# A change to a kernel

A Trainium2 kernel in raw Bass. Each change is traced through the code before it is run; then its result is given, and at the end why.

## The inputs

From the reference program:

~~~python
kernel_name = 'mk_flamingo_gated_d1_seqx_r8_60bf08'
~~~

The reference program's inputs, by name, type and shape:

~~~text
x: float32 [8, 128, 512]
ctx_4096: float32 [8, 128, 512]
g_xattn: float32 [1]
g_ffn: float32 [1]
L0_xattn_Wq: float32 [4096, 512]
L0_xattn_Wk: float32 [1024, 512]
L0_xattn_Wv: float32 [1024, 512]
L0_xattn_Wd: float32 [512, 4096]
L0_ffn_gate_q: int32 [1792, 512]
L0_ffn_gate_absmax: float32 [14336]
L0_ffn_up_q: int32 [1792, 512]
L0_ffn_up_absmax: float32 [14336]
L0_ffn_down_q: int32 [512, 1792]
L0_ffn_down_absmax: float32 [14336]
~~~

## The kernel

This version passes the check below. Parts that the changes do not touch are left out, as marked.

~~~python
from contextlib import ExitStack
import concourse.bass as bass
from concourse import mybir
ALU = mybir.AluOpType
ACT = mybir.ActivationFunctionType
F32 = mybir.dt.float32
F32R = mybir.dt.float32r
I32 = mybir.dt.int32
AX_X = mybir.AxisListType.X
P = 128
B, S, D = 8, 128, 512
TOK = B * S
HALF = TOK // 2
KT = D // P
NG, NE = 8, 4
M = 1792
MT = M // P
SCALE = float(P) ** -0.5
EPS = 1e-5
MASKED = -3.0e38
# ... lines 21 to 44 stand in the diff
    (10, 11): (0.0918029248714447, -0.029296472668647766),
    (12, 13): (0.12190712988376617, -0.16882582008838654),
# ... lines 47 to 49 left out
    (4, 5): (0.09966793656349182, 0.014562436379492283),
    (6, 7): (0.09105003625154495, 0.0),
# ... lines 52 to 69 stand in the diff
            return (on or stack).enter_context(nc.sbuf_tensor(name, shape, dt))
        def sem(name):
            return stack.enter_context(nc.semaphore(name))
        banks = [stack.enter_context(nc.psum_tensor(f"bank{i}", [P, D], F32)) for i in range(8)]
        proj_ps, s_ps, t_ps, o_ps, y_ps = banks[0:2], banks[2:4], banks[4], banks[5], banks[6:8]
# ... lines 75 to 88 left out
        line_at = sb("line_at", [P, 16])
        attn = ExitStack()
# ... lines 91 to 102 stand in the diff
        bias = [sb(f"bias{i}", [P, NE], F32, attn) for i in range(2)]
        rsum = [sb(f"rsum{i}", [P, NE], F32, attn) for i in range(2)]
        rinv = [sb(f"rinv{i}", [P, NE], F32, attn) for i in range(2)]
        q_raw = sb("q_raw", [P, CH], I32, attn)
        absmax = sb("absmax", [P, CH], F32, attn)
        q_c = [sb(f"q_c{i}", [P, CH], F32, attn) for i in range(2)]
# ... lines 109 to 112 left out
        pt_hi = sb("pt_hi", [P, NE, P], F32R, attn)
        pt_lo = sb("pt_lo", [P, NE, P], F32R, attn)
# ... lines 115 to 130 left out
        w_in = [sem(f"w_in{i}") for i in range(2)]
# ... lines 132 to 140 left out
        w_hi_done, w_split = sem("w_hi_done"), sem("w_split")
        proj_done, proj_hi, proj_split = sem("proj_done"), sem("proj_hi"), sem("proj_split")
# ... lines 143 to 145 left out
        o_done, ot_hi_done, ot_split = sem("o_done"), sem("ot_hi_done"), sem("ot_split")
        y_done, y_added = sem("y_done"), sem("y_added")
# ... lines 148 to 153 left out
        def f32(ap):
            return ap.bitcast(F32)
        def flat(tile):
            return tile[:, :, :].rearrange("p a b -> p (a b)")
        def flat4(tile):
            return tile[:, :, :, :].rearrange("p a k m -> p (a k m)")
        def h_cols(j, t=None):
            at, n = (j * TOK, TOK) if t is None else (j * TOK + t * HALF, HALF)
            return h[:, :, :].rearrange("p j t -> p (j t)")[:, bass.ds(at, n)]
        def wq(w, kt, e):
            at = e // 2 * W_QH + (kt * 2 + e % 2) * P
            return w[:, at:at + P]
# ... lines 166 to 197 stand in the diff
            if done:
                dve.wait_ge(y_added, (NG - 1) * B + b + 1)
# ... lines 200 to 202 left out
            dve.wait_ge(stats_done, done + b + 1)
            nc.vector.bn_aggr(mv[:, b, :], stats[:, b, :]).then_inc(mv_done, 1)
            dve.wait_ge(mv_done, done + b + 1)
            nc.vector.tensor_scalar(eps_var[:, b:b + 1], mv[:, b, 1:2], EPS, None, ALU.add).then_inc(eps_done, 1)
        def ln_power(pool, done, b):
            pool.wait_ge(eps_done, done + b + 1)
            nc.gpsimd.tensor_tensor(rstd[:, b:b + 1], eps_var[:, b:b + 1], minus_half[:, b:b + 1], ALU.pow).then_inc(rstd_done, 1)
        def ln_norm(dve, done, b):
            dve.wait_ge(rstd_done, done + b + 1)
            wait_past(dve, ln_turned, done + b - 1)
            nc.vector.tensor_scalar(xn[b % 2][:, :], xs[:, b, :], mv[:, b, 0:1], rstd[:, b:b + 1],
                                    ALU.subtract, ALU.mult).then_inc(xn_done, 1)
        def ln_turn(pe, done, b):
            pe.wait_ge(xn_done, done + b + 1)
            wait_past(pe, ln_split, done + b - 1)
            for k in range(KT):
                mm = nc.tensor.transpose(ln_bank(done, b)[:, k * P:(k + 1) * P], xn[b % 2][:, k * P:(k + 1) * P], ident[:, :])
            mm.then_inc(ln_turned, 1)
        def ln_high(act, done, b):
            act.wait_ge(ln_turned, done + b + 1)
            nc.scalar.activation(ln_hi[:, :, b * P:(b + 1) * P], ln_bank(done, b)[:, :].rearrange("p (k t) -> p k t", k=KT),
                                 ACT.Copy).then_inc(ln_hi_done, 1)
        def ln_low(dve, done, b):
            dve.wait_ge(ln_hi_done, done + b + 1)
            at = slice(b * P, (b + 1) * P)
            nc.vector.tensor_tensor(ln_lo[:, :, at], ln_bank(done, b)[:, :].rearrange("p (k t) -> p k t", k=KT),
                                    f32(ln_hi[:, :, at]), ALU.subtract).then_inc(ln_split, 1)
        block = stack.enter_context(nc.Block())
        @block.sync
        def _(sp):
# ... lines 233 to 236 left out
            for k in range(KT):
                sp.dma_start(ctx_raw[:, k, :], ctx_t[k * P:(k + 1) * P, :]).then_inc(ctx_in[k], 16)
            for b in range(4, B):
                load_x(b)
            sp.dma_start(gate_raw[:, :], gates.partition_broadcast(P)).then_inc(gates_in, 16)
            def load_q(c):
                wait_past(sp, qc_done, c)
                sp.dma_start(q_raw[:, :], ff_q[:, bass.ds(c * CH, CH)]).then_inc(q_in, 16)
            def load_absmax(c):
                for i in range(2):
                    sp.dma_start(absmax[64 * i:64 * (i + 1), :],
                                 ff_absmax[i, bass.ds(c * CH, CH)].partition_broadcast(64)).then_inc(absmax_in, 16)
            def store(c):
                sp.wait_ge(w_scaled, c + 1)
                sp.dma_start(ff_w[:, bass.ds(c * CH, CH)], w_out[:, :]).then_inc(w_stored, 16)
# ... lines 252 to 259 left out
            def load_gu(j, i, free):
                if free:
                    sp.wait_ge(gu_split, j - 1)
                sp.dma_start(gu_raw[i][:, :], ff_w[:, bass.ds(j * FF_J, 2 * D)]).then_inc(gu_in[i], 16)
            def load_dn(j, i, free):
# ... lines 265 to 271 stand in the diff
            for c in range(CHUNKS - 3, CHUNKS):
                store(c)
# ... lines 274 to 277 left out
            sp.wait_ge(w_stored, 16 * CHUNKS)
# ... lines 279 to 284 left out
            for b in range(B):
                sp.wait_ge(fin_done, b + 1)
                sp.dma_start(out[b], xs[:, b, :]).then_inc(out_done, 16)
# ... lines 288 to 307 stand in the diff
                                        ALU.mult).then_inc(norm_done, 1)
            def scale(c, i, ahead):
                pool.wait_ge(qc_done, c + (1 + ahead))
                pool.wait_ge(absmax_in, (c + 1) * 32)
                wait_past(pool, w_stored, c * 16)
                pool.wait_ge(env_done, c + 1)
                nc.gpsimd.tensor_tensor(w_out[:, :], line[i][8, 9][:, :], absmax[:, :], ALU.mult).then_inc(w_scaled, 1)
            def chunk(c, i):
                if isinstance(c, int) and c < 2:
                    pool.wait_ge(qc_done, c + 1)
                else:
                    scale(c - 2, i, 2)
# ... lines 320 to 346 stand in the diff
            pool.wait_ge(ident_zero, 1)
            nc.gpsimd.affine_select(out=ident[:, :], in_=ident[:, :], compare_op=ALU.not_equal, fill=1.0, base=0,
# ... lines 349 to 352 left out
            pool.wait_ge(half_set, 1)
# ... lines 354 to 380 stand in the diff
            with pool.Fori(0, MT // 2) as jj:
                for i in range(2):
# ... lines 383 to 402 stand in the diff
                    ins = nc.scalar.activation(prob[i][:, e, :], prob[i][:, e, :], ACT.Exp, bias=bias[i][:, e:e + 1],
                                               scale=SCALE, accum_out=rsum[i][:, e:e + 1])
                ins.then_inc(exp_done, 1)
            def pt_high(n):
                act.wait_ge(t_done, n + 1)
                nc.scalar.activation(flat(pt_hi), t_ps[:, :], ACT.Copy).then_inc(pt_hi_done, 1)
            def ot_high(n):
                act.wait_ge(o_done, n + 1)
                nc.scalar.activation(flat(ot_hi), o_ps[:, :], ACT.Copy).then_inc(ot_hi_done, 1)
            def chunk(c, i):
                act.wait_ge(qc_done, c + 1)
                wait_past(act, w_scaled, c - 1)
                for key in ACT_LINES:
# ... lines 416 to 442 stand in the diff
                ln_high(act, 0, b)
            first_piece(1)
            for b in range(2, 4):
                ln_high(act, 0, b)
            first_piece(2)
            for k in range(KT):
# ... lines 449 to 477 stand in the diff
                    wait_past(act, h_done, 2 * j + (t - 1))
                    nc.scalar.activation(silu[t][:, :], g_ps[i][t][:, :], ACT.Silu).then_inc(silu_done, 1)
            def down_parts(jj, i):
# ... lines 481 to 483 left out
                nc.scalar.activation(dn_hi[i][:, :], dn_raw[i][:, :], ACT.Copy).then_inc(dn_hi_done, 1)
                if isinstance(jj, int):
                    act.wait_ge(h_done, 2 * j + 2)
                nc.scalar.activation(h_hi[i][:, :], h_cols(j), ACT.Copy).then_inc(hh_done, 1)
# ... lines 488 to 497 left out
            with act.Fori(1, MT // 2) as jj:
                for i in range(2):
# ... lines 500 to 508 stand in the diff
                nc.vector.tensor_tensor(prob[i][:, :, :], s_ps[i][:, :].rearrange("p (e k) -> p e k", e=NE),
                                        mask[:, :].unsqueeze(1).to_broadcast([P, NE, P]), ALU.add).then_inc(s_masked, 1)
                dve.wait_ge(s_masked, n + 1)
                nc.vector.tensor_reduce(bias[i][:, :], prob[i][:, :, :], AX_X, ALU.max).then_inc(max_done, 1)
                dve.wait_ge(max_done, n + 1)
                nc.vector.tensor_scalar(bias[i][:, :], bias[i][:, :], -SCALE, None, ALU.mult).then_inc(bias_done, 1)
            def rinvs(n, i):
                dve.wait_ge(exp_done, n + 1)
                nc.vector.reciprocal(rinv[i][:, :], rsum[i][:, :]).then_inc(rinv_done, 1)
            def pt_low(n):
                dve.wait_ge(pt_hi_done, n + 1)
                nc.vector.tensor_tensor(flat(pt_lo), t_ps[:, :], f32(flat(pt_hi)), ALU.subtract).then_inc(pt_split, 1)
            def ot_low(n):
                dve.wait_ge(ot_hi_done, n + 1)
                nc.vector.tensor_tensor(flat(ot_lo), o_ps[:, :], f32(flat(ot_hi)), ALU.subtract).then_inc(ot_split, 1)
            def add_y(n, b):
                dve.wait_ge(y_done, n + 1)
                nc.vector.scalar_tensor_tensor(xs[:, b, :], y_ps[b % 2][:, :], gate[:, 0:1], xs[:, b, :],
                                               ALU.mult, ALU.add).then_inc(y_added, 1)
            def codes(c, i):
                dve.wait_ge(q_in, (c + 1) * 16)
                nc.vector.tensor_scalar(q_c[i][:, :], q_raw[:, :], -7.0, None, ALU.add).then_inc(qc_done, 1)
            def envelope(c, i, steps):
# ... lines 532 to 545 left out
                nc.vector.scalar_tensor_tensor(low[:, :], q_c[i][:, :], LINE[6, 7][0], low[:, :],
# ... lines 547 to 584 stand in the diff
                if b < B:
                    ln_stats(dve, 0, b)
                if 1 <= b <= B:
                    ln_norm(dve, 0, b - 1)
                if b >= 2:
                    ln_low(dve, 0, b - 2)
            for b in range(3):
                first_ln(b)
            first_piece(0)
            first_ln(3)
            first_piece(1)
            first_ln(4)
            first_piece(2)
# ... lines 598 to 621 stand in the diff
                    j = jj * 2 + i
# ... lines 623 to 627 left out
            with dve.Fori(0, MT // 2) as jj:
                for i in range(2):
                    j = jj * 2 + i
                    dve.wait_ge(hh_done, j + 1)
                    nc.vector.tensor_tensor(h_lo[i][:, :], h_cols(j), f32(h_hi[i][:, :]), ALU.subtract).then_inc(h_split, 1)
# ... lines 633 to 637 left out
        def _(pe):
            def product(dst, terms):
                for i, (a_hi, a_lo, b_hi, b_lo) in enumerate(terms):
                    nc.tensor.matmul(dst, a_hi, b_lo, start=(i == 0), stop=False)
# ... lines 642 to 665 stand in the diff
                at = slice(b % 2 * P, (b % 2 + 1) * P)
                keys = slice(b * P, (b + 1) * P)
                for e in range(NE):
# ... lines 669 to 718 stand in the diff
            pe.wait_ge(ln_split, 2)
            for i in range(PROJ_AHEAD):
                if i == 2:
# ... lines 722 to 739 stand in the diff
                                                      for k in range(KT)]).then_inc((g_done, u_done)[a], 1)
# ... lines 741 to 747 left out
            pe.wait_ge(ln_split, LN_T + B // 2)
# ... lines 749 to 752 left out
            pe.wait_ge(ln_split, LN_T + B)
# ... lines 754 to 760 left out
            def down(jj, first, last):
                for i in range(2):
# ... lines 763 to 765 left out
                    for b in range(B):
# ... lines 767 to 769 left out
                        mm = nc.tensor.matmul(banks[b][:, :], h_hi[i][:, toks], dn_hi[i][:, :], start=False, stop=(last and i == 1))
                        if last and i == 1:
                            mm.then_inc(fin_ready, 1)
                    if not (last and i == 1):
                        mm.then_inc(down_done, 1)
            down(0, True, False)
            with pe.Fori(1, MT // 2 - 1) as jj:
                down(jj, False, False)
            down(MT // 2 - 1, False, True)
_INS = ['x', 'ctx_4096', 'g_xattn', 'g_ffn', 'L0_xattn_Wq', 'L0_xattn_Wk', 'L0_xattn_Wv', 'L0_xattn_Wd',
        'L0_ffn_gate_q', 'L0_ffn_gate_absmax', 'L0_ffn_up_q', 'L0_ffn_up_absmax', 'L0_ffn_down_q', 'L0_ffn_down_absmax']
# ... lines 781 to 787 stand in the diff
    down = L0_ffn_down_q.reshape(D, MT, P).transpose(2, 1, 0)
    gu_absmax = [a.reshape(MT, P, KT, 2).transpose(3, 0, 2, 1).reshape(2, MT, D) for a in (L0_ffn_gate_absmax, L0_ffn_up_absmax)]
    down_absmax = L0_ffn_down_absmax.reshape(D, MT, 2).transpose(2, 1, 0)
    return {
# ... lines 792 to 798 stand in the diff
def kernel(**inputs):
# ... lines 800 to 809 left out
~~~

## The check

Each version is built for the chip and then run in the instruction-level simulator with its race detector on. The run must end, and the outputs must be finite and agree with the reference within bounds. A version can fail by a data race, a semaphore race, a deadlock, NaN or inf, wrong values, a read of memory that it has not written, or a refusal by the build. The simulator fills memory that was never written with NaN and refuses most reads of bytes that still belong to an earlier tile. The race detector takes semaphore waits and drains, with what follows from them, as order. Queue order serves between TensorE's matmuls and transposes, except in the row-tile case below; on another engine it does not order a compute instruction's write after an earlier compute instruction's read, whatever the distance. It also counts as data races, when nothing orders them, two engines on one PSUM bank and 32-partition quadrant, reads included; two matmuls from different row tiles of one tiling mode into one bank and quadrant; and two Pool instructions in which different Q7 cores both read or both write the same 16 partitions, the cores being counted from each operand's start partition. A wait on an engine's compute instruction covers its earlier compute instructions. Most reads of SBUF or PSUM bytes last written under another tensor's name are refused, padding included.

## Change 1, to the kernel above

~~~diff
--- before.py
+++ after.py
@@ -21,24 +21,28 @@
 W_QH = KT * 2 * P
 W_K = KT * P
 W_D = NE * D
-W_G = 2 * W_QH + 2 * W_K + W_D
-PIECE_COLS = ((W_G - W_D, W_D // 2), (W_G - W_D // 2, W_D // 2), (2 * W_QH, W_K), (2 * W_QH + W_K, W_K), (0, W_QH), (W_QH, W_QH))
-PIECES, PIECES_AHEAD = 6, 4
-PIECE = W_D // 2
-FIRST_PIECES = (4, 5, 2, 3)
-PIECES_AT = {2: (0, 1), 3: (2,), 4: (3,), 5: (4,), 6: (5,)}
+W_G = 2 * W_QH + W_K + W_D
+W_V = KT * 2 * P
+PIECE_COLS = {"q0": (0, W_QH), "q1": (W_QH, W_QH), "k": (2 * W_QH, W_K), "d0": (W_G - W_D, W_D // 2), "d1": (W_G - W_D // 2, W_D // 2),
+              "v0": (W_G, W_V // 2), "v1": (W_G + W_V // 2, W_V // 2)}
+PIECE = W_QH
 FF_J = 3 * D
 FF = MT * FF_J
 CHUNKS = NG * B
 CH = FF // CHUNKS
+TURN, TURNS = 2 * B, NG // 2
 T_LAG, O_LAG, Y_LAG, TURN_LAG = 1, 2, 3, 5
 LN_T = B
-TILES = (("q", 1, 0), ("k", 1), ("q", 1, 1), ("v", 1), ("q", 2, 0), ("v", 2), ("q", 2, 1), ("v", 3), ("q", 3, 0), ("q", 3, 1),
-         ("k", 0), ("q", 0, 0), ("q", 0, 1), ("v", 0))
-TILES_AT = ((0, 1), (2, 3), (4, 5), (6, 7), (8,), (9, 10), (11,), (12, 13))
-PROJ, PROJ_AHEAD = len(TILES), 4
-PROJ_OWN = PROJ - PROJ_AHEAD
-FIRST_TILES = (11, 12, 10, 13)
+TILES = ((0, "q0", 1), (0, "k", 1), (1, "q1", 1), (1, "v", 2), (2, "q0", 2), (3, "q1", 2), (3, "v", 3), (4, "q0", 3),
+         (5, "q1", 3), (5, "k", 0), (6, "q0", 0), (7, "q1", 0),
+         (8, "q0", 1), (8, "k", 1), (9, "q1", 1), (10, "q0", 2), (11, "q1", 2), (12, "q0", 3),
+         (13, "q1", 3), (13, "k", 0), (14, "q0", 0), (14, "v", 0), (15, "q1", 0), (15, "v", 1))
+PROJ, PROJ_AHEAD = len(TILES), 5
+FIRST_TILES = (20, 22, 19, 21, 23)
+PIECES = ((2, "d0"), (2, "d1"), (3, "k"), (5, "q0"), (6, "q1"),
+          (10, "d0"), (10, "d1"), (11, "k"), (12, "v0"), (12, "v1"), (13, "q0"), (14, "q1"))
+PIECES_AHEAD = 5
+FIRST_PIECES = (10, 11, 7, 8, 9)
 PAIR = 2 * P
 LINE = {
     (8, 9): (0.08134990185499191, -0.001769605907611549),
@@ -52,18 +56,23 @@
 }
 ACT_LINES = ((8, 9), (14, 15), (0, 1), (10, 11))
 POOL_LINES = ((2, 3), (4, 5), (12, 13))
-def tile_no(*tile):
-    return TILES.index(tile)
-def slot_tiles(b, last):
-    return tuple(n for n in (TILES_AT[b] if b < B else ()) if n < PROJ_OWN or not last)
-def second_tile(g, b, last):
-    if b == 0:
-        return () if isinstance(g, int) and g == 0 else tuple(n - PROJ for n in TILES_AT[-1][1:])
-    return slot_tiles(b - 1, last)[1:]
+def latest(things, slot, name, *more):
+    found = [n for n, (at, *what) in enumerate(things) if what == [name, *more]]
+    return max([n for n in found if things[n][0] < slot], default=found[-1] - len(things))
+def slot_things(things, s, ahead, last):
+    return tuple(n for n, thing in enumerate(things) if thing[0] == s and (n < len(things) - ahead or not last))
+def slot_tiles(s, last):
+    return slot_things(TILES, s, PROJ_AHEAD, last)
+def slot_pieces(s, last):
+    return slot_things(PIECES, s, PIECES_AHEAD, last)
+def second_tile(turn, s, last):
+    if s == 0:
+        return () if isinstance(turn, int) and turn == 0 else tuple(n - PROJ for n in slot_tiles(TURN - 1, False)[1:])
+    return slot_tiles(s - 1, last)[1:]
 def wait_past(engine, semaphore, count):
     if not isinstance(count, int) or count > 0:
         engine.wait_ge(semaphore, count)
-def flamingo(nc, x, ctx_t, gates, w_groups, ff_q, ff_absmax, out):
+def flamingo(nc, x, ctx_t, gates, w_groups, w_v, ff_q, ff_absmax, out):
     ff_w = nc.dram_tensor("ff_dequantised", (P, FF), F32, kind="Internal").ap()
     with ExitStack() as stack:
         def sb(name, shape, dt=F32, on=None):
@@ -91,12 +100,12 @@
         ctx_hi = sb("ctx_hi", [P, KT, TOK], F32R, attn)
         ctx_lo = sb("ctx_lo", [P, KT, TOK], F32R, attn)
         w_raw = [sb(f"w_raw{i}", [P, PIECE], F32, attn) for i in range(2)]
-        w_hi = sb("w_hi", [P, W_G], F32R, attn)
-        w_lo = sb("w_lo", [P, W_G], F32R, attn)
+        w_hi = sb("w_hi", [P, W_G + W_V], F32R, attn)
+        w_lo = sb("w_lo", [P, W_G + W_V], F32R, attn)
         k_hi = sb("k_hi", [P, TOK], F32R, attn)
         k_lo = sb("k_lo", [P, TOK], F32R, attn)
-        v_hi = sb("v_hi", [P, B, P], F32R, attn)
-        v_lo = sb("v_lo", [P, B, P], F32R, attn)
+        v_hi = sb("v_hi", [P, B, 2, P], F32R, attn)
+        v_lo = sb("v_lo", [P, B, 2, P], F32R, attn)
         q_hi = sb("q_hi", [P, 2, NE, PAIR], F32R, attn)
         q_lo = sb("q_lo", [P, 2, NE, PAIR], F32R, attn)
         prob = [sb(f"prob{i}", [P, NE, P], F32, attn) for i in range(2)]
@@ -166,32 +175,34 @@
         def wk(w, kt):
             return w[:, 2 * W_QH + kt * P:2 * W_QH + (kt + 1) * P]
         def wv(w, kt):
-            return w[:, 2 * W_QH + W_K + kt * P:2 * W_QH + W_K + (kt + 1) * P]
+            return w[:, W_G + kt * PAIR:W_G + (kt + 1) * PAIR]
         def wd(w, e):
             at = W_G - W_D + e * D
             return w[:, at:at + D]
-        def proj_src(n, bank):
-            return bank[:, 0:PAIR] if TILES[n][0] == "v" else bank[:, :]
         def proj_dst(n, v, k, q):
-            kind, at = TILES[n][:2]
-            if kind == "v":
-                return v[:, at * 2:(at + 1) * 2, :].rearrange("p b d -> p (b d)")
-            if kind == "k":
+            _, name, at = TILES[n]
+            if name == "v":
+                return v[:, at * 2:(at + 1) * 2, :, :].rearrange("p b g d -> p (b g d)")
+            if name == "k":
                 return k[:, at * HALF:(at + 1) * HALF]
-            heads = TILES[n][2] * 2
+            heads = int(name[1]) * 2
             return q[:, at % 2, heads:heads + 2, :].rearrange("p e t -> p (e t)")
-        def made(g, n):
-            return g * PROJ + (PROJ_AHEAD + n)
-        def nproj(g, n):
-            return g * PROJ + (PROJ_AHEAD + n + 1)
-        def npiece(g, p):
-            return g * PIECES + (PIECES_AHEAD + p + 1)
-        def piece(p, raw, w):
-            at, n = PIECE_COLS[p]
-            return raw[p % 2][:, 0:n], w[:, at:at + n]
-        def batch_of(g, b, lag):
-            n = g * B + (b - lag)
-            return None if isinstance(n, int) and not 0 <= n < NG * B else n
+        def made(turn, n):
+            return turn * PROJ + (PROJ_AHEAD + n)
+        def proj_bank(n):
+            return proj_ps[(PROJ_AHEAD + n) % 2]
+        def nproj(turn, n):
+            return turn * PROJ + (PROJ_AHEAD + n + 1)
+        def npiece(turn, p):
+            return turn * len(PIECES) + (PIECES_AHEAD + p + 1)
+        def piece(p, w):
+            at, n = PIECE_COLS[PIECES[p][1]]
+            return w[:, at:at + n]
+        def piece_raw(p, i):
+            return w_raw[i][:, 0:PIECE_COLS[PIECES[p][1]][1]]
+        def before(turn, s, lag):
+            n = turn * TURN + (s - lag)
+            return (None if isinstance(n, int) and not 0 <= n < NG * B else n), (s - lag) % B
         def ln_bank(done, b):
             return (proj_ps if done else y_ps)[b % 2]
         def ln_stats(dve, done, b):
@@ -265,7 +276,7 @@
                 if free:
                     sp.wait_ge(dn_split, j - 1)
                 sp.dma_start(dn_raw[i][:, :], ff_w[:, bass.ds(j * FF_J + 2 * D, D)]).then_inc(dn_in[i], 16)
-            sp.wait_ge(proj_done, nproj(NG - 1, tile_no("v", 3)))
+            sp.wait_ge(proj_done, nproj(TURNS - 1, latest(TILES, TURN, "k", 1)))
             sp.wait_ge(w_stored, 16 * (CHUNKS - 3))
             for i in range(2):
                 load_gu(i, i, False)
@@ -288,20 +299,27 @@
             sp.wait_ge(out_done, 16 * B)
         @block.gpsimd
         def _(pool):
-            def load_w(g, p):
-                at, n = PIECE_COLS[p]
-                of = g if p < 2 else g + 1
-                pool.dma_start(w_raw[p % 2][:, 0:n], w_groups[of, :, at:at + n]).then_inc(w_in[p % 2], 16)
-            def low_w(g, p):
-                raw, lo = piece(p, w_raw, w_lo)
-                pool.wait_ge(w_hi_done, npiece(g, p))
-                nc.gpsimd.tensor_tensor(lo, raw, f32(piece(p, w_raw, w_hi)[1]), ALU.subtract).then_inc(w_split, 1)
-            def next_w(g, pieces):
+            def load_w(turn, p, i):
+                slot, name = PIECES[p]
+                if name[0] == "v":
+                    half = int(name[1]) * (W_V // 2)
+                    src = w_v[turn + 1, :, half:half + W_V // 2]
+                else:
+                    at, n = PIECE_COLS[name]
+                    src = w_groups[turn * 2 + (slot // B + (name[0] != "d")), :, at:at + n]
+                pool.dma_start(piece_raw(p, i), src).then_inc(w_in[i], 16)
+            def low_w(turn, p):
+                pool.wait_ge(w_hi_done, npiece(turn, p))
+                nc.gpsimd.tensor_tensor(piece(p, w_lo), piece_raw(p, (PIECES_AHEAD + p) % 2), f32(piece(p, w_hi)),
+                                        ALU.subtract).then_inc(w_split, 1)
+            def next_w(turn, pieces, last):
                 for p in pieces:
-                    low_w(g, p)
+                    low_w(turn, p)
                 for p in pieces:
-                    pool.wait_ge(w_split, npiece(g, p))
-                    load_w(g + (p + 2) // PIECES, (p + 2) % PIECES)
+                    if last and p + 2 >= len(PIECES) - PIECES_AHEAD:
+                        continue
+                    pool.wait_ge(w_split, npiece(turn, p))
+                    load_w(turn + (p + 2) // len(PIECES), (p + 2) % len(PIECES), (PIECES_AHEAD + p) % 2)
             def norm(n, i):
                 pool.wait_ge(rinv_done, n + 1)
                 nc.gpsimd.tensor_tensor(prob[i][:, :, :], prob[i][:, :, :], rinv[i][:, :].unsqueeze(2).to_broadcast([P, NE, P]),
@@ -320,27 +338,24 @@
                 for key in POOL_LINES:
                     a, o = LINE[key]
                     nc.gpsimd.tensor_scalar(line[i][key][:, :], q_c[i][:, :], a, o, ALU.mult, ALU.add).then_inc(pool_lines, 1)
-            def slot(g, b, last):
-                if b < B:
-                    chunk(g * B + b, b % 2)
-                    norm(g * B + b, b % 2)
-                elif b < B + 2:
-                    scale(g * B + b - 2, b % 2, 0)
-                if not last:
-                    next_w(g, PIECES_AT.get(b, ()))
-                elif b == Y_LAG - 1:
-                    for p in PIECES_AT[b]:
-                        low_w(g, p)
-                if last and 0 <= b - Y_LAG < B:
-                    ln_power(pool, LN_T, b - Y_LAG)
+            def slot(turn, s, last):
+                n, b = before(turn, s, 0)
+                if s < TURN:
+                    chunk(n, b % 2)
+                    norm(n, b % 2)
+                elif s < TURN + 2:
+                    scale(turn * TURN + s - 2, b % 2, 0)
+                next_w(turn, slot_pieces(s, last), last)
+                if last and s - Y_LAG >= B:
+                    ln_power(pool, LN_T, s - Y_LAG - B)
             def low_gu(j, i):
                 pool.wait_ge(gu_hi_done, j + 1)
                 nc.gpsimd.tensor_tensor(flat4(gu_lo[i]), gu_raw[i][:, :], f32(flat4(gu_hi[i])), ALU.subtract).then_inc(gu_split, 1)
             def low_dn(j, i):
                 pool.wait_ge(dn_hi_done, j + 1)
                 nc.gpsimd.tensor_tensor(dn_lo[i][:, :], dn_raw[i][:, :], f32(dn_hi[i][:, :]), ALU.subtract).then_inc(dn_split, 1)
-            load_w(-1, FIRST_PIECES[0])
-            load_w(-1, FIRST_PIECES[1])
+            load_w(-1, FIRST_PIECES[0], 0)
+            load_w(-1, FIRST_PIECES[1], 1)
             nc.gpsimd.memset(ident[:, :], 0.0).then_inc(ident_zero, 1)
             nc.gpsimd.memset(mask[:, :], 0.0).then_inc(mask_zero, 1)
             nc.gpsimd.memset(minus_half[:, :], -0.5).then_inc(half_set, 1)
@@ -354,27 +369,30 @@
             for b in range(3):
                 ln_power(pool, 0, b)
             pool.wait_ge(w_split, 1)
-            load_w(-1, FIRST_PIECES[2])
+            load_w(-1, FIRST_PIECES[2], 0)
             ln_power(pool, 0, 3)
             pool.wait_ge(w_split, 2)
-            load_w(-1, FIRST_PIECES[3])
+            load_w(-1, FIRST_PIECES[3], 1)
+            pool.wait_ge(w_split, 3)
+            load_w(-1, FIRST_PIECES[4], 0)
             for k in range(0, KT, 2):
                 pool.wait_ge(ctx_hi_done, k + 1)
                 nc.gpsimd.tensor_tensor(ctx_lo[:, k, :], ctx_raw[:, k, :], f32(ctx_hi[:, k, :]), ALU.subtract).then_inc(ctx_split, 1)
             for b in range(4, B):
                 ln_power(pool, 0, b)
-            for i in range(2):
-                pool.wait_ge(w_split, i + 3)
-                load_w(0, i)
-            for b in range(B):
-                slot(0, b, False)
-            with pool.Fori(1, NG - 1) as g:
-                for b in range(B):
-                    slot(g, b, False)
-            for b in range(B + Y_LAG):
-                slot(NG - 1, b, True)
-                if b >= B + 1:
-                    low_gu(b - B - 1, b - B - 1)
+            pool.wait_ge(w_split, 4)
+            load_w(0, 0, 1)
+            pool.wait_ge(w_split, 5)
+            load_w(0, 1, 0)
+            for s in range(TURN):
+                slot(0, s, False)
+            with pool.Fori(1, TURNS - 1) as turn:
+                for s in range(TURN):
+                    slot(turn, s, False)
+            for s in range(TURN + Y_LAG):
+                slot(TURNS - 1, s, True)
+                if s >= TURN + 1:
+                    low_gu(s - TURN - 1, s - TURN - 1)
             with pool.Fori(1, MT // 2) as jj:
                 for i in range(2):
                     low_gu(jj * 2 + i, i)
@@ -383,20 +401,21 @@
                     low_dn(jj * 2 + i, i)
         @block.scalar
         def _(act):
-            def high_part(p):
-                raw, hi = piece(p, w_raw, w_hi)
-                nc.scalar.activation(hi, raw, ACT.Copy).then_inc(w_hi_done, 1)
-            def high_w(g, p):
-                act.wait_ge(w_in[p % 2], g * (PIECES // 2 * 16) + (p // 2 + PIECES_AHEAD // 2 + 1) * 16 )
-                if p < 2:
-                    wait_past(act, y_done, g * B)
+            def high_part(p, i):
+                nc.scalar.activation(piece(p, w_hi), piece_raw(p, i), ACT.Copy).then_inc(w_hi_done, 1)
+            def high_w(turn, p):
+                slot, name = PIECES[p]
+                nth = PIECES_AHEAD + p
+                act.wait_ge(w_in[nth % 2], turn * (len(PIECES) // 2 * 16) + (nth // 2 + 1) * 16)
+                if name[0] == "d":
+                    wait_past(act, y_done, turn * TURN + slot // B * B)
                 else:
-                    used = {2: ("k", 1), 3: ("v", 3), 4: ("q", 3, 0), 5: ("q", 3, 1)}[p]
-                    act.wait_ge(proj_done, nproj(g, tile_no(*used)))
-                high_part(p)
-            def proj_high(done, n, i):
+                    user = ("v", 3) if name[0] == "v" else (name, 3 if name[0] == "q" else 1)
+                    wait_past(act, proj_done, nproj(turn, latest(TILES, slot, *user)))
+                high_part(p, nth % 2)
+            def proj_high(done, n, bank):
                 act.wait_ge(proj_done, done + 1)
-                nc.scalar.activation(proj_dst(n, v_hi, k_hi, q_hi), proj_src(n, proj_ps[i]), ACT.Copy).then_inc(proj_hi, 1)
+                nc.scalar.activation(proj_dst(n, v_hi, k_hi, q_hi), bank[:, :], ACT.Copy).then_inc(proj_hi, 1)
             def exps(n, i):
                 act.wait_ge(bias_done, n + 1)
                 for e in range(NE):
@@ -416,27 +435,31 @@
                     fn = ACT.Relu if key == (8, 9) else ACT.Identity
                     nc.scalar.activation(line[i][key][:, :], q_c[i][:, :], fn, bias=line_at[:, key[0]:key[0] + 1],
                                          scale=LINE[key][0]).then_inc(act_lines, 1)
-            def slot(g, b, last):
-                for n in second_tile(g, b, last):
-                    proj_high(made(g, n), n, n % 2)
-                if b < B:
-                    exps(g * B + b, b % 2)
-                if (n := batch_of(g, b, O_LAG)) is not None:
+            def slot(turn, s, last):
+                for n in second_tile(turn, s, last):
+                    proj_high(made(turn, n), n, proj_bank(n))
+                if s < TURN:
+                    n, b = before(turn, s, 0)
+                    exps(n, b % 2)
+                n, _ = before(turn, s, O_LAG)
+                if n is not None:
                     ot_high(n)
-                if (n := batch_of(g, b, T_LAG)) is not None:
+                n, _ = before(turn, s, T_LAG)
+                if n is not None:
                     pt_high(n)
-                for p in PIECES_AT.get(b, ()):
-                    if p < 2 or not last:
-                        high_w(g, p)
-                if b < B:
-                    chunk(g * B + b, b % 2)
-                for n in slot_tiles(b, last)[:1]:
-                    proj_high(made(g, n), n, n % 2)
-                if last and 0 <= b - TURN_LAG < B:
-                    ln_high(act, LN_T, b - TURN_LAG)
+                for p in slot_pieces(s, last):
+                    high_w(turn, p)
+                if s < TURN:
+                    chunk(turn * TURN + s, s % 2)
+                for n in slot_tiles(s, last)[:1]:
+                    proj_high(made(turn, n), n, proj_bank(n))
+                if last and s - TURN_LAG >= B:
+                    ln_high(act, LN_T, s - TURN_LAG - B)
             def first_piece(i):
                 act.wait_ge(w_in[i % 2], (i // 2 + 1) * 16)
-                high_part(FIRST_PIECES[i])
+                high_part(FIRST_PIECES[i], i % 2)
+            def first_tile(i):
+                proj_high(i, FIRST_TILES[i], proj_ps[i % 2])
             act.wait_ge(line_at_set, len(ACT_LINES))
             first_piece(0)
             for b in range(2):
@@ -449,29 +472,30 @@
                 act.wait_ge(ctx_in[k], 16)
                 nc.scalar.activation(ctx_hi[:, k, :], ctx_raw[:, k, :], ACT.Copy).then_inc(ctx_hi_done, 1)
                 if k < 2:
-                    proj_high(k, FIRST_TILES[k], k)
+                    first_tile(k)
             first_piece(3)
+            first_piece(4)
             for b in range(4, 6):
                 ln_high(act, 0, b)
-            for i in range(2):
-                proj_high(2 + i, FIRST_TILES[2 + i], i)
+            for i in range(2, PROJ_AHEAD):
+                first_tile(i)
             for b in range(6, B):
                 ln_high(act, 0, b)
             act.wait_ge(gates_in, 16)
             nc.scalar.activation(gate[:, :], gate_raw[:, :], ACT.Tanh).then_inc(gate_done, 1)
-            for b in range(B):
-                slot(0, b, False)
-            with act.Fori(1, NG - 1) as g:
-                for b in range(B):
-                    slot(g, b, False)
+            for s in range(TURN):
+                slot(0, s, False)
+            with act.Fori(1, TURNS - 1) as turn:
+                for s in range(TURN):
+                    slot(turn, s, False)
             def high_gu(j, i, pair):
                 act.wait_ge(gu_in[i], (pair + 1) * 16)
                 wait_past(act, u_done, 2 * (j - 1))
                 nc.scalar.activation(flat4(gu_hi[i]), gu_raw[i][:, :], ACT.Copy).then_inc(gu_hi_done, 1)
-            for b in range(B + TURN_LAG):
-                slot(NG - 1, b, True)
-                if B <= b < B + 2:
-                    high_gu(b - B, b - B, 0)
+            for s in range(TURN + TURN_LAG):
+                slot(TURNS - 1, s, True)
+                if TURN <= s < TURN + 2:
+                    high_gu(s - TURN, s - TURN, 0)
             def silus(j, i):
                 for t in range(2):
                     act.wait_ge(g_done, 2 * j + (t + 1))
@@ -500,9 +524,9 @@
                     down_parts(jj, i)
         @block.vector
         def _(dve):
-            def proj_low(done, n, i):
+            def proj_low(done, n, bank):
                 dve.wait_ge(proj_hi, done + 1)
-                nc.vector.tensor_tensor(proj_dst(n, v_lo, k_lo, q_lo), proj_src(n, proj_ps[i]),
+                nc.vector.tensor_tensor(proj_dst(n, v_lo, k_lo, q_lo), bank[:, :],
                                         f32(proj_dst(n, v_hi, k_hi, q_hi)), ALU.subtract).then_inc(proj_split, 1)
             def softmax(n, i):
                 dve.wait_ge(s_done, n + 1)
@@ -547,38 +571,45 @@
                                                ALU.mult, ALU.min).then_inc(env_step, 1)
                 dve.wait_ge(env_step, c * 6 + 6)
                 nc.vector.scalar_tensor_tensor(up[:, :], low[:, :], 0.0, up[:, :], ALU.min, ALU.add).then_inc(env_done, 1)
-            def slot(g, b, last):
-                if b < B:
-                    softmax(g * B + b, b % 2)
-                for n in second_tile(g, b, last):
-                    proj_low(made(g, n), n, n % 2)
-                env = batch_of(g, b, 1) if b <= B else None
-                if env is not None:
-                    envelope(env, (b - 1) % 2, "first")
-                if (n := batch_of(g, b, Y_LAG)) is not None:
-                    add_y(n, (b - Y_LAG) % B)
-                if b < B:
-                    rinvs(g * B + b, b % 2)
-                if (n := batch_of(g, b, O_LAG)) is not None:
+            def slot(turn, s, last):
+                if s < TURN:
+                    n, b = before(turn, s, 0)
+                    softmax(n, b % 2)
+                for n in second_tile(turn, s, last):
+                    proj_low(made(turn, n), n, proj_bank(n))
+                chunk, i = before(turn, s, 1) if s <= TURN else (None, 0)
+                if chunk is not None:
+                    envelope(chunk, i % 2, "first")
+                n, b = before(turn, s, Y_LAG)
+                if n is not None:
+                    add_y(n, b)
+                if s < TURN:
+                    n, b = before(turn, s, 0)
+                    rinvs(n, b % 2)
+                n, _ = before(turn, s, O_LAG)
+                if n is not None:
                     ot_low(n)
-                if (n := batch_of(g, b, T_LAG)) is not None:
+                n, _ = before(turn, s, T_LAG)
+                if n is not None:
                     pt_low(n)
-                if last and 0 <= b - Y_LAG < B:
-                    ln_stats(dve, LN_T, b - Y_LAG)
-                if last and 0 <= b - Y_LAG - 1 < B:
-                    ln_norm(dve, LN_T, b - Y_LAG - 1)
-                if env is not None:
-                    envelope(env, (b - 1) % 2, "rest")
-                if b < (B - 1 if last else B):
-                    codes(g * B + b + 1, (b + 1) % 2)
-                for n in slot_tiles(b, last)[:1]:
-                    proj_low(made(g, n), n, n % 2)
-                if last and 0 <= b - TURN_LAG < B:
-                    ln_low(dve, LN_T, b - TURN_LAG)
+                if last and B + Y_LAG <= s < TURN + Y_LAG:
+                    ln_stats(dve, LN_T, s - Y_LAG - B)
+                if last and B + Y_LAG + 1 <= s < TURN + Y_LAG + 1:
+                    ln_norm(dve, LN_T, s - Y_LAG - 1 - B)
+                if chunk is not None:
+                    envelope(chunk, i % 2, "rest")
+                if s < (TURN - 1 if last else TURN):
+                    codes(turn * TURN + (s + 1), (s + 1) % 2)
+                for n in slot_tiles(s, last)[:1]:
+                    proj_low(made(turn, n), n, proj_bank(n))
+                if last and s - TURN_LAG >= B:
+                    ln_low(dve, LN_T, s - TURN_LAG - B)
             def first_piece(i):
-                raw, lo = piece(FIRST_PIECES[i], w_raw, w_lo)
                 dve.wait_ge(w_hi_done, i + 1)
-                nc.vector.tensor_tensor(lo, raw, f32(piece(FIRST_PIECES[i], w_raw, w_hi)[1]), ALU.subtract).then_inc(w_split, 1)
+                nc.vector.tensor_tensor(piece(FIRST_PIECES[i], w_lo), piece_raw(FIRST_PIECES[i], i % 2),
+                                        f32(piece(FIRST_PIECES[i], w_hi)), ALU.subtract).then_inc(w_split, 1)
+            def first_tile(i):
+                proj_low(i, FIRST_TILES[i], proj_ps[i % 2])
             for key in ACT_LINES:
                 nc.vector.memset(line_at[:, key[0]:key[0] + 1], LINE[key][1]).then_inc(line_at_set, 1)
             def first_ln(b):
@@ -598,24 +629,25 @@
             for k in range(1, KT, 2):
                 dve.wait_ge(ctx_hi_done, k + 1)
                 nc.vector.tensor_tensor(ctx_lo[:, k, :], ctx_raw[:, k, :], f32(ctx_hi[:, k, :]), ALU.subtract).then_inc(ctx_split, 1)
-                proj_low(k // 2, FIRST_TILES[k // 2], k // 2)
+                first_tile(k // 2)
             first_piece(3)
+            first_piece(4)
             for b in range(5, 8):
                 first_ln(b)
-            for i in range(2):
-                proj_low(2 + i, FIRST_TILES[2 + i], i)
+            for i in range(2, PROJ_AHEAD):
+                first_tile(i)
             for b in range(8, B + 2):
                 first_ln(b)
             codes(0, 0)
             dve.wait_ge(gate_done, 1)
             dve.wait_ge(mask_done, 1)
-            for b in range(B):
-                slot(0, b, False)
-            with dve.Fori(1, NG - 1) as g:
-                for b in range(B):
-                    slot(g, b, False)
-            for b in range(B + TURN_LAG):
-                slot(NG - 1, b, True)
+            for s in range(TURN):
+                slot(0, s, False)
+            with dve.Fori(1, TURNS - 1) as turn:
+                for s in range(TURN):
+                    slot(turn, s, False)
+            for s in range(TURN + TURN_LAG):
+                slot(TURNS - 1, s, True)
             dve.wait_ge(w_stored, 16 * CHUNKS)
             with dve.Fori(0, MT // 2) as jj:
                 for i in range(2):
@@ -642,24 +674,23 @@
                     nc.tensor.matmul(dst, a_lo, b_hi, start=False, stop=False)
                     mm = nc.tensor.matmul(dst, a_hi, b_hi, start=False, stop=(i == len(terms) - 1))
                 return mm
-            def project(done, n, i):
+            def project(done, n, dst):
                 wait_past(pe, proj_split, done - 1)
-                kind, at = TILES[n][:2]
-                dst = proj_ps[i]
-                if kind == "v":
+                _, name, at = TILES[n]
+                if name == "v":
                     for t in range(2):
                         toks = slice((at * 2 + t) * P, (at * 2 + t + 1) * P)
-                        mm = product(dst[:, t * P:(t + 1) * P],
+                        mm = product(dst[:, t * PAIR:(t + 1) * PAIR],
                                      [(ctx_hi[:, k, toks], ctx_lo[:, k, toks], wv(w_hi, k), wv(w_lo, k)) for k in range(KT)])
-                elif kind == "q":
+                elif name == "k":
+                    cols = slice(at * HALF, (at + 1) * HALF)
+                    mm = product(dst[:, :], [(wk(w_hi, k), wk(w_lo, k), ctx_hi[:, k, cols], ctx_lo[:, k, cols]) for k in range(KT)])
+                else:
                     cols = slice(at * PAIR, (at + 1) * PAIR)
                     for t in range(2):
-                        e = TILES[n][2] * 2 + t
+                        e = int(name[1]) * 2 + t
                         mm = product(dst[:, t * PAIR:(t + 1) * PAIR],
                                      [(wq(w_hi, k, e), wq(w_lo, k, e), ln_hi[:, k, cols], ln_lo[:, k, cols]) for k in range(KT)])
-                else:
-                    cols = slice(at * HALF, (at + 1) * HALF)
-                    mm = product(dst[:, :], [(wk(w_hi, k), wk(w_lo, k), ctx_hi[:, k, cols], ctx_lo[:, k, cols]) for k in range(KT)])
                 mm.then_inc(proj_done, 1)
             def scores(n, b):
                 wait_past(pe, s_masked, n - 1)
@@ -669,50 +700,52 @@
                     mm = product(s_ps[b % 2][:, e * P:(e + 1) * P],
                                  [(q_hi[:, b // 2 % 2, e, at], q_lo[:, b // 2 % 2, e, at], k_hi[:, keys], k_lo[:, keys])])
                 mm.then_inc(s_done, 1)
-            def turn(n, i):
+            def turn_over(n, i):
                 pe.wait_ge(norm_done, n + 1)
                 wait_past(pe, pt_split, n)
                 for e in range(NE):
                     mm = nc.tensor.transpose(t_ps[:, e * P:(e + 1) * P], prob[i][:, e, :], ident[:, :])
                 mm.then_inc(t_done, 1)
-            def attend(n, b):
+            def attend(n, b, of):
                 pe.wait_ge(pt_split, n + 1)
                 wait_past(pe, ot_split, n)
-                product(o_ps[:, :], [(v_hi[:, b, :], v_lo[:, b, :], flat(pt_hi), flat(pt_lo))]).then_inc(o_done, 1)
-            def out_project(g, n, b):
+                product(o_ps[:, :], [(v_hi[:, b, of, :], v_lo[:, b, of, :], flat(pt_hi), flat(pt_lo))]).then_inc(o_done, 1)
+            def out_project(n, b, half_of_wd):
                 pe.wait_ge(ot_split, n + 1)
                 wait_past(pe, y_added, n - 1)
                 for e in range(NE):
                     if b == 0 and e % 2 == 0:
-                        pe.wait_ge(w_split, npiece(g, e // 2))
+                        pe.wait_ge(w_split, half_of_wd[e // 2])
                     nc.tensor.matmul(y_ps[b % 2][:, :], ot_hi[:, e, :], wd(w_lo, e), start=(e == 0), stop=False)
                     nc.tensor.matmul(y_ps[b % 2][:, :], ot_lo[:, e, :], wd(w_hi, e), start=False, stop=False)
                     mm = nc.tensor.matmul(y_ps[b % 2][:, :], ot_hi[:, e, :], wd(w_hi, e), start=False, stop=(e == NE - 1))
                 mm.then_inc(y_done, 1)
-            q_for = {0: tile_no("q", 0, 1) - PROJ, 2: tile_no("q", 1, 1), 4: tile_no("q", 2, 1), 6: tile_no("q", 3, 1)}
-            v_for = {0: tile_no("v", 0) - PROJ, 2: tile_no("v", 1), 4: tile_no("v", 2), 6: tile_no("v", 3)}
-            pieces_for = {tile_no("k", 0): 2, tile_no("q", 0, 0): 4, tile_no("q", 0, 1): 5}
-            def slot(g, b, last):
-                if b < B:
-                    if b in q_for:
-                        pe.wait_ge(proj_split, nproj(g, q_for[b]))
-                    scores(g * B + b, b)
-                if (n := batch_of(g, b, Y_LAG)) is not None:
-                    out_project(g, n, (b - Y_LAG) % B)
-                if (n := batch_of(g, b, O_LAG)) is not None:
-                    if b >= O_LAG and b - O_LAG in v_for:
-                        pe.wait_ge(proj_split, nproj(g, v_for[b - O_LAG]))
-                    attend(n, (b - O_LAG) % B)
-                if (n := batch_of(g, b, T_LAG)) is not None:
-                    turn(n, (b - T_LAG) % 2)
-                for t in slot_tiles(b, last):
-                    if t in pieces_for:
-                        pe.wait_ge(w_split, npiece(g, pieces_for[t]))
-                    project(made(g, t), t, t % 2)
-                if last and b == TURN_LAG:
-                    pe.wait_ge(proj_split, nproj(g, tile_no("q", 3, 0)))
-                if last and 0 <= b - TURN_LAG < 6:
-                    ln_turn(pe, LN_T, b - TURN_LAG)
+            def slot(turn, s, last):
+                if s < TURN:
+                    n, b = before(turn, s, 0)
+                    if b % 2 == 0:
+                        pe.wait_ge(proj_split, nproj(turn, latest(TILES, s, "q1", b // 2)))
+                    scores(n, b)
+                n, b = before(turn, s, Y_LAG)
+                if n is not None:
+                    out_project(n, b, [npiece(turn, latest(PIECES, s, name)) for name in ("d0", "d1")])
+                n, b = before(turn, s, O_LAG)
+                if n is not None:
+                    if O_LAG <= s < B + O_LAG and b % 2 == 0:
+                        pe.wait_ge(proj_split, nproj(turn, latest(TILES, s, "v", b // 2)))
+                    attend(n, b, (s - O_LAG) // B % 2)
+                n, b = before(turn, s, T_LAG)
+                if n is not None:
+                    turn_over(n, b % 2)
+                for t in slot_tiles(s, last):
+                    _, name, at = TILES[t]
+                    if at == 0:
+                        pe.wait_ge(w_split, npiece(turn, latest(PIECES, s, "v1" if name == "v" else name)))
+                    project(made(turn, t), t, proj_bank(t))
+                if last and s == B + TURN_LAG:
+                    pe.wait_ge(proj_split, nproj(turn, latest(TILES, s, "q0", 3)))
+                if last and 0 <= s - TURN_LAG - B < 6:
+                    ln_turn(pe, LN_T, s - TURN_LAG - B)
             pe.wait_ge(ident_done, 1)
             for b in range(2):
                 ln_turn(pe, 0, b)
@@ -722,18 +755,18 @@
                     for b in range(2, 4):
                         ln_turn(pe, 0, b)
                     pe.wait_ge(ctx_split, KT)
-                pe.wait_ge(w_split, i + 1)
-                project(i, FIRST_TILES[i], i % 2)
+                pe.wait_ge(w_split, i + 1 if i < 3 else 5)
+                project(i, FIRST_TILES[i], proj_ps[i % 2])
             for b in range(4, B):
                 ln_turn(pe, 0, b)
             pe.wait_ge(ln_split, B)
-            for b in range(B):
-                slot(0, b, False)
-            with pe.Fori(1, NG - 1) as g:
-                for b in range(B):
-                    slot(g, b, False)
-            for b in range(B + Y_LAG):
-                slot(NG - 1, b, True)
+            for s in range(TURN):
+                slot(0, s, False)
+            with pe.Fori(1, TURNS - 1) as turn:
+                for s in range(TURN):
+                    slot(turn, s, False)
+            for s in range(TURN + Y_LAG):
+                slot(TURNS - 1, s, True)
             def hidden_tile(i, a, t):
                 cols = slice(t * HALF, (t + 1) * HALF)
                 product((g_ps, u_ps)[a][i][t][:, :], [(gu_hi[i][:, a, k, :], gu_lo[i][:, a, k, :], ln_hi[:, k, cols], ln_lo[:, k, cols])
@@ -781,7 +814,8 @@
 def lay_out(x, ctx_4096, g_xattn, g_ffn, L0_xattn_Wq, L0_xattn_Wk, L0_xattn_Wv, L0_xattn_Wd,
             L0_ffn_gate_q, L0_ffn_gate_absmax, L0_ffn_up_q, L0_ffn_up_absmax, L0_ffn_down_q, L0_ffn_down_absmax):
     import numpy as np
-    kv = [w.reshape(NG, P, KT, P).transpose(0, 3, 2, 1).reshape(NG, P, KT * P) for w in (L0_xattn_Wk, L0_xattn_Wv)]
+    wk = L0_xattn_Wk.reshape(NG, P, KT, P).transpose(0, 3, 2, 1).reshape(NG, P, KT * P)
+    wv = L0_xattn_Wv.reshape(NG // 2, 2 * P, KT, P).transpose(0, 3, 2, 1).reshape(NG // 2, P, KT * 2 * P)
     wq = L0_xattn_Wq.reshape(NG, 2, 2 * P, KT, P).transpose(0, 4, 1, 3, 2).reshape(NG, P, KT * NE * P)
     wd = L0_xattn_Wd.reshape(D, NG, NE, P).transpose(1, 3, 2, 0).reshape(NG, P, NE * D)
     gu = [q.reshape(MT, P, KT, P).transpose(3, 0, 2, 1).reshape(P, MT, D) for q in (L0_ffn_gate_q, L0_ffn_up_q)]
@@ -792,7 +826,8 @@
         "x": x,
         "ctx_t": ctx_4096.reshape(TOK, D).T,
         "gates": np.concatenate([g_xattn, g_ffn]),
-        "w_groups": np.concatenate([wq, *kv, wd], axis=2),
+        "w_groups": np.concatenate([wq, wk, wd], axis=2),
+        "w_v": wv,
         "ff_q": np.concatenate([*gu, down], axis=2).reshape(P, FF),
         "ff_absmax": np.concatenate([*gu_absmax, down_absmax], axis=2).reshape(2, FF),
     }
~~~

### Trace

1. Hunks in diff order.
   - Constants: W_G 5120 → 4608, W_V = 1024, PIECE = 1024. A turn is 16 slots (two groups), with 24 tiles, 12 pieces and PROJ_AHEAD 4 → 5. There are five first tiles and five first pieces.
   - Helpers: `latest`, `slot_things`, `second_tile`; new argument `w_v`.
   - SBUF: w_hi and w_lo get 5632 columns; v_hi and v_lo become [P, 8, 2, 128].
   - Indexing: `wv`, `proj_dst`, `made`, `nproj`, `npiece`, `piece_raw`, `before`.
   - SP: the wait on `proj_done` before the gu loads.
   - Pool: weight loads, low parts, fifth start load.
   - ACT: `high_w` waits, `first_piece(4)`, first tiles 2 to 4.
   - DVE: `proj_low`, slots, `first_piece(4)`, first tiles 2 to 4.
   - PE: `project`, `attend` with `of`, `out_project`, slots, start-up loop of five projects.
   - Host: `w_groups` without Wv, new `w_v`.

2. Space. w_hi and w_lo grow by 512 columns × 4 B × 2 = 4096 B. v_hi and v_lo grow by 4096 B each. The growth is 12,288 B per partition. The tiles of lines 75-88, 109-112 and 115-130, with any sharing of bytes among them, are left out, so no total can be formed. This stays open as a risk.

3. Weight pieces. Do the start loads agree with buffers and counts? FIRST_PIECES (10, 11, 7, 8, 9) are q0, q1, k, v0, v1 on buffers 0, 1, 0, 1, 0. For turn -1, `w_groups[turn * 2 + (slot // B + (name[0] != "d"))` gives -2 + 1 + 1 = 0, and `w_v[turn + 1` gives 0. The next load, `load_w(0, 0, 1)`, is number 5, and `high_w(0, 0)` has nth = 5: it waits for w_in[1] at (5 // 2 + 1) * 16 = 48, the third load of buffer 1. With 12 pieces a turn, each buffer gets 6 × 16 = 96 per turn. The counts match.

4. Overwriting weights. Piece k at slot 3 waits for `latest(TILES, 3, "k", 1)` = 1 (slot 0). At slot 11 it finds tile 13 (slot 8). q0 at slot 5 finds tile 7 and q1 at slot 6 finds tile 8. v0 and v1 at slot 12 wait for v 3, tile 6. d0 at slot 2 waits for y_done at turn * 16, and at slot 10 for turn * 16 + 8. Each is the last reader of the old weights. Pool's w_lo write follows w_hi_done, so those waits cover it too.

5. v, k and q in the steady state. v 0 is remade in slot 14, when batches 0 and 1 of the second group were attended in slots 10 and 11. v 3 is remade at slot 3, after attends in slots 0 and 1 for the previous batches 6 and 7. k 0 at slot 5 follows scores of slots 0 to 3. k 1 at slot 8 follows scores of slots 4 to 7 and is first used at slot 12, behind q1 2 (tile 16). Each remake is a PE project after its old readers, and ACT waits for proj_done.

6. PSUM of a v tile. Two products of 256 columns now fill one bank. The second start comes after the first group's last matmul, and the columns are disjoint. Per the Trainium skill's PSUM page a start clears bits over the bank, not data, so the completed first half survives.

7. Start-up, PE side. The loop is `for i in range(PROJ_AHEAD):`, now i = 0 to 4. At i = 2 it issues `ln_turn(pe, 0, b)` for b 2 and 3 and waits for `ctx_split`. After the loop comes `for b in range(4, B): ln_turn(pe, 0, b)`. Each `project` opens with `wait_past(pe, proj_split, done - 1)`. The thresholds for i = 0 to 4 are none, none, 1, 2, 3. Is proj_split = 3 reachable before ln_turn(4)?

8. Start-up, DVE side. `first_tile(k // 2)` for k = 1, 3 gives first tiles 0 and 1, so proj_split = 2. Then come `first_piece(3)`, `first_piece(4)`, `for b in range(5, 8): first_ln(b)`, and only then `for i in range(2, PROJ_AHEAD): first_tile(i)`. The third increment of proj_split therefore stands behind first_ln(5), (6) and (7).
   first_ln(5) does stats 5, norm 4 and low 3. ln_norm(4) waits for ln_turned ≥ 3 and ln_low(3) for ln_hi_done ≥ 4; ln_turn(2) and (3) were issued at i = 2, so both can be met.
   first_ln(6) does stats 6, norm 5 and low 4. ln_norm(5) waits for ln_turned ≥ 4, which is met. `ln_low(dve, 0, 4)` then waits for `ln_hi_done` ≥ 5.

9. Start-up, ACT side. ln_hi_done = 5 comes from `ln_high(act, 0, 4)`, which waits for ln_turned ≥ 5. It stands before `for i in range(2, PROJ_AHEAD): first_tile(i)`, so ACT has not done `proj_high(2, ...)` either. ln_turned = 5 is incremented only by ln_turn(4) on PE, after project(4).

10. Closing the ring. PE at project(4) waits for proj_split ≥ 3. That increment needs proj_high(2) on ACT and then proj_low(2) on DVE. ACT stops at ln_high(4), waiting for ln_turn(4), and DVE stops at ln_low(4) behind ACT. ln_turn(4) follows project(4) in PE's queue.
    Could another instruction raise proj_split? Its only increment is in `proj_low`, and the slots come later in DVE's stream. Could w_split stop PE earlier? Project 3 needs w_split 5, from DVE's first_piece(4); Pool loads that piece after w_split 3, so it arrives and PE gets as far as project(4).
    With PROJ_AHEAD = 4 the last threshold was 2, met by tiles 0 and 1, so the old version had no such ring.

11. Remaining places. The last turn skips tiles 19 and up (`n < len(things) - ahead`) and loads nothing for p + 2 ≥ 7. SP waits for tile 13, the last ctx reader of the last turn. `w_v` on the host is [4, 128, 1024] with kt-major rows of 256, matching `wv`. Nothing further is found.

12. Weighing. The ring of step 10 holds on every schedule, since each wait depends on fixed queue order, and it comes before any output. The extra 12 KiB of step 2 might be refused earlier by the build, but the printed lines cannot settle it. The forecast is that PE stops at the fifth start-up project, with ACT at ln_high(4) and DVE at ln_low(4), and the run never ends.

Verdict before the run: it deadlocks (chance of passing: 3 in 100).

### Result

The version deadlocked.

~~~text
DeadlockException: Deadlock detected!
simulate(): machine quiescent with 58 timeline(s) still parked — deadlock:
  core 0 I-1123: parked on SemWait { wait: SyncWait { sync_type: semaphore, id: 135, ant_name: Some("ln_turned"), wait_mode: sem_ge_imm, wait_value: Some(5), wait_reg: None }, receive_overhead_ns: 8 }
  core 0 I-234: parked on SemWait { wait: SyncWait { sync_type: semaphore, id: 132, ant_name: Some("eps_done"), wait_mode: sem_ge_imm, wait_value: Some(8), wait_reg: None }, receive_overhead_ns: 35 }
[cut]
~~~

## Trying a fix

Step 10 found this ring. `ln_turned` ≥ 5 is `ln_high(act, 0, 4)`; `eps_done` ≥ 8 is Pool's `ln_power` for b = 7, whose statistics stand behind DVE's `ln_low(dve, 0, 4)`. PE must issue turns 4 and 5 before project 4. The rest of the message is cut.

~~~diff
--- before.py
+++ after.py
@@ -756,7 +756,10 @@
                         ln_turn(pe, 0, b)
                     pe.wait_ge(ctx_split, KT)
+                if i == 4:
+                    for b in range(4, 6):
+                        ln_turn(pe, 0, b)
                 pe.wait_ge(w_split, i + 1 if i < 3 else 5)
                 project(i, FIRST_TILES[i], proj_ps[i % 2])
-            for b in range(4, B):
+            for b in range(6, B):
                 ln_turn(pe, 0, b)
             pe.wait_ge(ln_split, B)
~~~

Turns 4 and 5 release `ln_high` 4 and 5, so DVE finishes `first_ln(7)` and reaches first tile 2, which lets project 4 start. Turn 7 must stay behind project 4, because its norm follows the first tiles on DVE. The turns use `y_ps`, not the projection banks, and no count or space changes. The steady slots recount cleanly; a clash of the left-out feed-forward tiles with the grown attention tiles remains the main risk. Chance of passing: 84 in 100.

The patched version passed the check.

The run confirms that the patched version, not run on a chip, ends with outputs in bounds. The patch cures the fault and keeps all five projects. "PE must issue turns 4 and 5 before project 4" is too strong: it holds while `first_tile(2)` follows `ln_high` 5 on ACT or `first_ln(7)` on DVE. Moving that call ahead of `ln_high` 4 on ACT and of `first_ln(6)` on DVE is another place to mend (not run). Given up: project 4 can no longer run ahead of those turns.

## Why change 1 failed

The deciding rule is queue order: an engine stopped at a wait does not issue what follows it, so a wait whose increment depends on work later in the waiting engine's own queue is never met. A chip given the same waits would hang too (not run); the Trainium skill's hang page names unsatisfiable waits as a cause. Before the change four trips asked for at most 2, met by the first two tiles, although ACT and DVE had the same order.

The trace in hindsight. The forecast was right. Steps 7 to 10 decided it, and they hold when recounted. Step 10's stop in `first_ln(6)` leaves seven statistics done, 0 to 6, which agrees with the parked Pool wait. The doubt left open in step 2, 12,288 bytes of growth beside left-out tiles, is settled for the build, since the failing version reached the simulator. Steps 3 to 6 and 11 found no second fault. The deadlocked run does not test their later slots, but the patched version keeps those lines and passed.

To carry over. When a loop gains a trip, compute the wait threshold of the new trip and find where each other engine issues the matching increment. Then check that nothing ahead of it in those queues waits, directly or through another engine, for work the looping engine issues only after that wait, in a later trip or after the loop.
